# A change to a kernel

A Trainium2 kernel in Tile for eight cores. Each change is traced through the code before it is run; then its result is given, and at the end why.

## The inputs

From the reference program:

~~~python
kernel_name = 'mk_seq_postln_d1_jaxref_r8_c66989'
~~~

The reference program's inputs, by name, type and shape, before any split over the cores:

~~~text
L0_attn_x: bfloat16 [2, 1024, 128]
L0_attn_qkv_w: bfloat16 [384, 128]
L0_attn_qkv_b: bfloat16 [384]
L0_attn_out_w: bfloat16 [128, 128]
L0_attn_out_b: bfloat16 [128]
L0_ffn_ln1_weight: bfloat16 [128]
L0_ffn_ln1_bias: bfloat16 [128]
L0_ffn_ln2_weight: bfloat16 [128]
L0_ffn_ln2_bias: bfloat16 [128]
L0_ffn_qkv_weight: bfloat16 [256, 128]
L0_ffn_proj_weight: bfloat16 [128, 128]
L0_ffn_router_weight: bfloat16 [128, 8]
L0_ffn_moe_w1: bfloat16 [8, 128, 512]
L0_ffn_moe_w2: bfloat16 [8, 512, 128]
~~~

## The kernel

This version passes the check below.

~~~python
import numpy as np
import ml_dtypes
import concourse.bass as bass
import concourse.tile as tile
from concourse import mybir
from concourse.kernels.custom_comms.mesh import tile_mesh_allgather_device
F32 = mybir.dt.float32
BF16 = mybir.dt.bfloat16
ACTF = mybir.ActivationFunctionType
OP = mybir.AluOpType
AX = mybir.AxisListType
GROUPS = [list(range(8))]
EPS = 1e-5
CAP = 640.0
def input_shard_spec():
    return {}
def _slots(c):
    pair = (c & 4) | ((c & 2) ^ 2)
    quad = (c & 4) ^ 4
    return [c, c ^ 1, pair, pair + 1, quad, quad + 1, quad + 2, quad + 3]
def _tables():
    bf = ml_dtypes.bfloat16
    slopes = 0.5 ** np.arange(16, dtype=np.float64)
    idx = np.arange(128)
    eye = np.eye(128)
    upper = (idx[:, None] < idx[None, :]).astype(np.float64)
    center = eye - 1.0 / 128.0
    head = ((idx[:, None] // 8) == np.arange(16)[None, :]).astype(np.float64)
    first = np.concatenate([eye, head], axis=1).astype(bf)
    sq = np.concatenate([upper, np.ones((128, 128)), center], axis=1).astype(bf)
    dec = np.exp(-slopes[None, :, None] * np.abs(idx[:, None, None] - idx[None, None, :]))
    dec = dec.reshape(128, 2048).astype(bf)
    fq = np.stack([np.exp(-slopes[None, :] * (128 - idx[:, None])), np.exp(-slopes[None, :] * idx[:, None]), np.ones((128, 16))], axis=2)
    stat = fq.reshape(128, 48).astype(np.float32)
    per = np.zeros((8, 128, 224 + 8), np.float32)
    for c in range(8):
        f = np.zeros((128, 7, 16, 2))
        for t, j in enumerate(_slots(c)[1:]):
            if j > c:
                f[:, t, :, 0] = np.exp(-slopes[None, :] * (128 * (j - c - 1) + idx[:, None]))
            else:
                f[:, t, :, 1] = np.exp(-slopes[None, :] * (128 * (c - j) - idx[:, None]))
        per[c, :, :224] = f.reshape(128, 224)
        per[c, :, 224:232] = (np.arange(8) < c).astype(np.float32)
    return first, sq, dec, stat, per
def kernel(tc, ins, outs):
    nc = tc.nc
    out = outs[0]
    ins = {k: v[:] for k, v in ins.items()}
    x = ins["L0_attn_x"]
    first_np, sq_np, dec_np, stat_np, per_np = _tables()
    first_d = nc.inline_tensor(first_np, name="tab_first")
    sq_d = nc.inline_tensor(sq_np, name="tab_sq")
    dec_d = nc.inline_tensor(dec_np, name="tab_dec")
    stat_d = nc.inline_tensor(stat_np, name="tab_stat")
    per_d = nc.inline_tensor(per_np, name="tab_per")
    pid = nc.sync.partition_id()
    PE, ACT, DVE, POOL = (mybir.EngineType.PE, mybir.EngineType.Activation, mybir.EngineType.DVE, mybir.EngineType.Pool)
    with (
        nc.allow_non_contiguous_dma("small vectors"),
        nc.allow_low_precision("bf16 matmul operands"),
        tc.sbuf_pool(name="const", bufs=1) as cp,
        tc.sbuf_pool(name="work", bufs=2) as wp,
        tc.sbuf_pool(name="probs", bufs=4) as pp,
        tc.psum_pool(name="ps_s", bufs=2) as ps_s,
        tc.psum_pool(name="ps_a", bufs=2) as ps_a,
        tc.psum_pool(name="ps_m", bufs=2) as ps_m,
    ):
        def ct(shape, dt, name):
            return cp.tile(shape, dt, name=name)
        def wt(shape, dt, name):
            return wp.tile(shape, dt, name=name, tag=name)
        def mt(shape, dt, name):
            return ps_m.tile(shape, dt, name=name, tag="m")
        first = ct([128, 144], BF16, "first")
        nc.scalar.dma_start(out=first[:], in_=first_d[:])
        ident, head = first[:, 0:128], first[:, 128:144]
        qw_n = ct([128, 3, 128], BF16, "qw_n")
        nc.scalar.dma_start(out=qw_n[:], in_=ins["L0_attn_qkv_w"].rearrange("(a p) d -> p a d", p=128))
        qbr = ct([1, 16, 3, 8], BF16, "qbr")
        nc.scalar.dma_start(out=qbr[:].rearrange("p h e d -> p (h e d)"), in_=ins["L0_attn_qkv_b"].unsqueeze(0))
        sq = ct([128, 384], BF16, "sq")
        nc.scalar.dma_start(out=sq[:], in_=sq_d[:])
        upper, ones, center = (sq[:, i * 128:(i + 1) * 128] for i in range(3))
        c2 = (pid & 4) + 2 - (pid & 2)
        c4 = 4 - (pid & 4)
        c1 = (pid & 6) + 1 - (pid & 1)
        xo_n = [ct([128, 128], BF16, f"xo_n{b}") for b in range(2)]
        nc.sync.dma_start(out=xo_n[0][:], in_=x[0, bass.ds(pid * 128, 128), :])
        xn1 = ct([128, 2, 128], BF16, "xn1")
        nc.sync.dma_start(out=xn1[:], in_=x[:, bass.ds(c1 * 128, 128), :].rearrange("b p d -> p b d"))
        xn2 = [ct([128, 2, 128], BF16, f"xn2{b}") for b in range(2)]
        xn4 = [ct([128, 4, 128], BF16, f"xn4{b}") for b in range(2)]
        per = ct([128, 232], F32, "per")
        dec = ct([128, 2, 1024], BF16, "dec")
        for b in range(2):
            nc.sync.dma_start(out=xn2[b][:], in_=x[b, bass.ds(c2 * 128, 256), :].rearrange("(n p) d -> p n d", p=128))
            if b == 0:
                nc.sync.dma_start(out=per[:], in_=per_d[bass.ds(pid, 1)].rearrange("o p f -> (o p) f"))
                nc.sync.dma_start(out=dec[:].rearrange("p a f -> p (a f)"), in_=dec_d[:])
            nc.sync.dma_start(out=xn4[b][:], in_=x[b, bass.ds(c4 * 128, 512), :].rearrange("(n p) d -> p n d", p=128))
            if b == 0:
                nc.sync.dma_start(out=xo_n[1][:], in_=x[1, bass.ds(pid * 128, 128), :])
        stat = ct([128, 48], F32, "stat")
        nc.sync.dma_start(out=stat[:], in_=stat_d[:])
        rows = ct([4, 128], BF16, "rows")
        for r, nm in enumerate(["L0_ffn_ln1_weight", "L0_ffn_ln1_bias", "L0_ffn_ln2_weight", "L0_ffn_ln2_bias"]):
            nc.sync.dma_start(out=rows[r:r + 1, :], in_=ins[nm].unsqueeze(0))
        orow = ct([1, 128], BF16, "orow")
        nc.sync.dma_start(out=orow[:], in_=ins["L0_attn_out_b"].unsqueeze(0))
        ow_n = ct([128, 128], BF16, "ow_n")
        nc.sync.dma_start(out=ow_n[:], in_=ins["L0_attn_out_w"])
        w2_n = ct([128, 2, 128], BF16, "w2_n")
        nc.sync.dma_start(out=w2_n[:], in_=ins["L0_ffn_qkv_weight"].rearrange("(a p) d -> p a d", p=128))
        pw_n = ct([128, 128], BF16, "pw_n")
        nc.sync.dma_start(out=pw_n[:], in_=ins["L0_ffn_proj_weight"])
        rw_b = ct([128, 8], BF16, "rw_b")
        nc.sync.dma_start(out=rw_b[:], in_=ins["L0_ffn_router_weight"])
        m1 = ct([128, 8, 512], BF16, "m1")
        nc.sync.dma_start(out=m1[:], in_=ins["L0_ffn_moe_w1"].rearrange("e d f -> d e f"))
        m2 = ct([128, 8, 4, 128], BF16, "m2")
        nc.sync.dma_start(out=m2[:], in_=ins["L0_ffn_moe_w2"].rearrange("e (c p) d -> p e c d", p=128))
        fq = stat[:].rearrange("p (h s) -> p h s", s=3)
        ftab = per[:, 0:224].rearrange("p (t h s) -> p t h s", t=7, h=16)
        before = per[:, 224:232]
        xTo = [ct([128, 128], BF16, f"xTo{b}") for b in range(2)]
        xTg = [{1: ct([128, 1, 128], BF16, f"xTa{b}"), 2: ct([128, 2, 128], BF16, f"xTb{b}"), 4: ct([128, 4, 128], BF16, f"xTc{b}")} for b in range(2)]
        kTg = [{0: ct([128, 1, 128], BF16, f"kTo{b}"), 1: ct([128, 1, 128], BF16, f"kTa{b}"), 2: ct([128, 2, 128], BF16, f"kTb{b}"), 4: ct([128, 4, 128], BF16, f"kTc{b}")} for b in range(2)]
        qx = [[ct([128, 8, 128], BF16, f"qx{b}{g}") for g in range(2)] for b in range(2)]
        v0 = [ct([128, 16, 9], BF16, f"v0{b}") for b in range(2)]
        vv = [[ct([128, 16, 2, 9], BF16, f"vv{b}_{t}") for t in range(1, 8)] for b in range(2)]
        wT = ct([128, 3, 16, 8], BF16, "wT")
        wqT, wkT, wvT = (wT[:, i].rearrange("p h d -> p (h d)") for i in range(3))
        hm = ct([128, 16, 128], BF16, "hm")
        mhalf = ct([128, 1], F32, "mhalf")
        one_sq = ct([128, 128], BF16, "one_sq")
        qbp = ct([128, 3, 16, 8], BF16, "qbp")
        btm = ct([128, 128], BF16, "btm")
        fin = [ct([128, 128], BF16, f"fin{b}") for b in range(2)]
        gat = [ct([128, 8, 128], BF16, f"gat{b}") for b in range(2)]
        idf = ct([128, 128], F32, "idf")
        cenf = ct([128, 128], F32, "cenf")
        qs_ = {}
        L = {}
        acc, oo = {}, {}
        SCALE = float(1 / np.sqrt(8.0))
        def xt_of(b, k):
            return xTo[b][:].unsqueeze(1) if k == 0 else xTg[b][k][:]
        def copy(eng, dst, src):
            if eng is nc.scalar:
                nc.scalar.activation(dst, src, ACTF.Identity)
            else:
                eng.tensor_copy(dst, src)
        def load_x(b, k, eng):
            n = max(k, 1)
            src = {0: xo_n[b][:].unsqueeze(1), 1: xn1[:, b:b + 1, :], 2: xn2[b][:], 4: xn4[b][:]}[k]
            p1 = mt([128, n, 128], BF16, "ps_xt")
            for i in range(n):
                nc.tensor.transpose(p1[:, i, :], src[:, i, :], ident)
            copy(eng, xt_of(b, k), p1[:])
        def make_k(b, k, eng):
            n = max(k, 1)
            p2 = mt([128, n, 128], F32, "ps_k")
            nc.tensor.matmul(p2[:].rearrange("p n j -> p (n j)"), wkT, xt_of(b, k).rearrange("p n j -> p (n j)"), start=True, stop=True)
            copy(eng, kTg[b][k][:], p2[:])
        def make_q(b, eng):
            p3 = mt([128, 128], F32, "ps_q")
            nc.tensor.matmul(p3[:], wqT, xTo[b][:], start=True, stop=False)
            nc.tensor.matmul(p3[:], qbp[:, 0].rearrange("p h d -> p (h d)"), one_sq[:], start=False, stop=True)
            qs = qs_[b] = ct([128, 128], BF16, f"qs{b}")
            if eng is nc.scalar:
                nc.scalar.activation(qs[:], p3[:], ACTF.Identity, scale=SCALE)
            else:
                nc.vector.tensor_scalar(qs[:], p3[:], SCALE, None, op0=OP.mult)
        def make_qx(b, g, lo=0, hi=8):
            nc.vector.tensor_tensor(qx[b][g][:, lo:hi], qs_[b][:].unsqueeze(1).broadcast_to([128, hi - lo, 128]), hm[:, 8 * g + lo:8 * g + hi], op=OP.mult)
        def make_v(b, ts, eng):
            p4 = mt([128, len(ts), 16, 8], F32, "ps_v")
            for i, t in enumerate(ts):
                k = 0 if t == 0 else 1 if t == 1 else 2 if t < 4 else 4
                nc.tensor.matmul(p4[:, i].rearrange("p h d -> p (h d)"), xt_of(b, k)[:, t - k, :], wvT, start=True, stop=True)
            for i, t in enumerate(ts):
                if t == 0:
                    nc.vector.tensor_copy(v0[b][:, :, 0:8], p4[:, i])
                else:
                    eng.tensor_tensor(
                        vv[b][t - 1][:, :, :, 0:8],
                        p4[:, i].unsqueeze(2).broadcast_to([128, 16, 2, 8]),
                        ftab[:, t - 1].unsqueeze(3).broadcast_to([128, 16, 2, 8]),
                        op=OP.mult)
        def kblock(b, t):
            k = 0 if t == 0 else 1 if t == 1 else 2 if t < 4 else 4
            return kTg[b][k][:, t - k, :]
        chunks = [(0, t, g) for t in range(8) for g in range(2)] + [(1, t, g) for g in range(2) for t in range(8)]
        prob = {}
        def score(i):
            b, t, g = chunks[i]
            sp = ps_s.tile([128, 2, 512], F32, name="sp", tag="s")
            for j in range(2):
                nc.tensor.matmul(sp[:, j, :], kblock(b, t), qx[b][g][:, 4 * j:4 * j + 4, :].rearrange("p s n -> p (s n)"), start=True, stop=True)
            pr = prob[i] = pp.tile([128, 8, 128], BF16, name="pr", tag="pr")
            nc.scalar.activation(pr[:].rearrange("p h n -> p (h n)"), sp[:].rearrange("p r n -> p (r n)"), ACTF.Exp)
        def decay(i):
            b, t, g = chunks[i]
            pd = wt([128, 8, 128], BF16, "pd")
            nc.vector.tensor_mul(pd[:].rearrange("p h n -> p (h n)"), prob[i][:].rearrange("p h n -> p (h n)"), dec[:, g, :])
            prob[i] = pd
        def apply_v(i):
            b, t, g = chunks[i]
            pr = prob.pop(i)
            fresh = b not in acc
            if fresh:
                acc[b] = ps_a.tile([128, 16, 27], F32, name=f"acc{b}", tag="a")
            for hh in range(8):
                h = 8 * g + hh
                if t == 0:
                    nc.tensor.matmul(acc[b][:, h, 18:27], pr[:, hh, :], v0[b][:, h, :], start=(fresh and hh == 0), stop=False, skip_group_check=True)
                else:
                    nc.tensor.matmul(acc[b][:, h, 0:18], pr[:, hh, :], vv[b][t - 1][:, h].rearrange("p s d -> p (s d)"), start=(fresh and hh == 0), stop=(t == 7), skip_group_check=True)
        def finish_attn(b, h0, n):
            a = acc[b][:, h0:h0 + n]
            if b not in oo:
                oo[b] = ct([128, 16, 8], BF16, f"o{b}")
            t1 = wt([128, n, 3, 9], F32, f"t1_{n}")
            nc.vector.tensor_tensor(t1[:], a.rearrange("p h (s d) -> p h s d", s=3),
                                    fq[:, h0:h0 + n].unsqueeze(3).broadcast_to([128, n, 3, 9]), op=OP.mult)
            t2 = wt([128, n, 9], F32, f"t2_{n}")
            nc.vector.tensor_reduce(t2[:], t1[:].rearrange("p h s d -> p h d s"), axis=AX.X, op=OP.add)
            rc = wt([128, n, 1], F32, f"rc_{n}")
            nc.vector.reciprocal(rc[:], t2[:, :, 8:9])
            nc.vector.tensor_tensor(oo[b][:, h0:h0 + n, :], t2[:, :, 0:8], rc[:].broadcast_to([128, n, 8]), op=OP.mult)
        def late1():
            psr = mt([128, 8], BF16, "ps_rows")
            nc.tensor.transpose(psr[:, 0:4], rows[:], ident[0:4, 0:4])
            cols = ct([128, 4], F32, "cols")
            nc.vector.tensor_copy(cols[:], psr[:, 0:4])
            L["l1w"], L["l1b"], L["l2w"], L["l2b"] = (cols[:, i:i + 1] for i in range(4))
        def late_bv():
            bvp = mt([128, 1], F32, "ps_bv")
            nc.tensor.matmul(bvp[:], qbp[:, 2].rearrange("p h d -> p (h d)"), one_sq[:, 0:1], start=True, stop=True)
            bvb = L["bvb"] = ct([128, 1], BF16, "bvb")
            nc.vector.tensor_copy(bvb[:], bvp[:])
        def late2():
            p = mt([128, 4, 128], BF16, "ps_lw")
            for i, w in enumerate([ow_n[:], pw_n[:], w2_n[:, 0, :], w2_n[:, 1, :]]):
                nc.tensor.transpose(p[:, i, :], w, ident)
            lw = L["lw"] = ct([128, 4, 128], BF16, "lw")
            nc.vector.tensor_copy(lw[:], p[:])
            L["woT"] = lw[:, 0, :]
            wp = L["wpT"] = ct([128, 128], BF16, "wpTh")
            nc.gpsimd.tensor_scalar(wp[:], lw[:, 1, :], 0.5, None, op0=OP.mult)
        def scale_weights():
            w2T = L["w2T"] = L["lw"][:, 2:4, :].rearrange("p a c -> p (a c)")
            w2s = L["w2s"] = ct([128, 256], BF16, "w2s")
            nc.vector.tensor_scalar(w2s[:], w2T, L["l1w"], None, op0=OP.mult)
            bb = L["bb"] = ct([128, 128], BF16, "bb")
            nc.gpsimd.tensor_copy(bb[:], L["l1b"].broadcast_to([128, 128]))
            rwf = L["rwf"] = ct([128, 8], F32, "rwf")
            nc.gpsimd.tensor_copy(rwf[:], rw_b[:])
            rws = L["rws"] = ct([128, 8], F32, "rws")
            nc.vector.tensor_scalar(rws[:], rw_b[:], L["l2w"], None, op0=OP.mult)
            lbb = L["lbb"] = ct([128, 128], F32, "lbb")
            nc.gpsimd.tensor_copy(lbb[:], L["l2b"].broadcast_to([128, 128]))
        def late3():
            bb, w2T, w2s = L["bb"], L["w2T"], L["w2s"]
            pb = mt([128, 256], F32, "ps_b")
            nc.tensor.matmul(pb[:], bb[:], w2T, start=True, stop=True)
            b2 = L["b2"] = ct([128, 8, 4, 8], F32, "b2")
            nc.vector.tensor_copy(b2[:].rearrange("p g e d -> p (g e d)"), pb[:])
            pc = mt([128, 256], F32, "ps_c")
            nc.tensor.matmul(pc[:], center, w2s[:], start=True, stop=True)
            w2c = L["w2c"] = ct([128, 256], BF16, "w2c")
            nc.vector.tensor_copy(w2c[:], pc[:])
        def late4():
            pt = mt([1, 128], F32, "ps_t")
            nc.tensor.matmul(pt[:], L["bvb"][:], L["woT"], start=True, stop=True)
            nc.vector.tensor_tensor(btm[0:1, :], pt[:], orow[:], op=OP.add)
            rwf, rws, lbb = L["rwf"], L["rws"], L["lbb"]
            pr = mt([128, 2, 8], F32, "ps_rw")
            nc.tensor.matmul(pr[:, 0, :], cenf[:], rws[:], start=True, stop=True)
            nc.tensor.matmul(pr[:, 1, :], lbb[:], rwf[:], start=True, stop=True)
            rwc = ct([128, 2, 8], F32, "rwc")
            nc.vector.tensor_copy(rwc[:], pr[:])
            L["rwc"], L["lb"] = rwc[:, 0, :], rwc[:, 1, :]
        def var_of(src, name):
            st = wt([128, 6], F32, "st")
            nc.vector.bn_stats(st[:], src)
            mv = wt([128, 2], F32, "mv" + name)
            return st, mv
        def rsqrt(mv, name, a, c):
            ve = wt([128, 1], F32, "ve" + name)
            nc.vector.tensor_scalar(ve[:], mv[:, 1:2], a, c, op0=OP.mult, op1=OP.add)
            rs = wt([128, 1], F32, "rs" + name)
            nc.gpsimd.tensor_tensor(rs[:], ve[:], mhalf[:], op=OP.pow)
            return rs
        S_ = {0: {}, 1: {}}
        def pre_y(b):
            pyy = mt([128, 2, 128], F32, "ps_y")
            xo = xTo[b][:]
            nc.tensor.matmul(pyy[:, 0, :], xo, ident, start=True, stop=False, skip_group_check=True)
            nc.tensor.matmul(pyy[:, 0, :], one_sq[:], btm[:], start=False, stop=False, skip_group_check=True)
            nc.tensor.matmul(pyy[:, 1, :], ident, xo, start=False, stop=False, skip_group_check=True)
            nc.tensor.matmul(pyy[:, 1, :], btm[:], one_sq[:], start=False, stop=False, skip_group_check=True)
            S_[b]["py"] = pyy
        def post_attn(b):
            S = S_[b]
            late_act = nc.scalar if b == 1 else nc.vector
            p = mt([128, 128], BF16, "ps_oT")
            nc.tensor.transpose(p[:], oo[b][:].rearrange("p h d -> p (h d)"), ident)
            oT = wt([128, 128], BF16, "oT")
            nc.vector.tensor_copy(oT[:], p[:])
            yield
            pyy = S["py"]
            nc.tensor.matmul(pyy[:, 0, :], oT[:], L["woT"], start=False, stop=False, skip_group_check=True)
            nc.tensor.matmul(pyy[:, 1, :], L["woT"], oT[:], start=False, stop=True, skip_group_check=True)
            py, pyT = pyy[:, 0, :], pyy[:, 1, :]
            st, mv = var_of(py, "a")
            yT = wt([128, 128], BF16, "yT")
            nc.vector.tensor_copy(yT[:], pyT)
            nc.vector.bn_aggr(mv[:], st[:])
            rs1 = rsqrt(mv, "n", 1.0 + EPS, EPS * EPS)
            rs0 = rsqrt(mv, "a", 1.0, EPS)
            yield
            pq = mt([128, 256], F32, "ps_q2")
            nc.tensor.matmul(pq[:], yT[:], L["w2c"][:], start=True, stop=True)
            yield
            q2 = ct([128, 8, 4, 8], F32, f"q2_{b}")
            bias = L["b2"] if b == 0 else S_[0]["b2"]
            nc.vector.scalar_tensor_tensor(q2[:].rearrange("p g e d -> p (g e d)"), pq[:], rs1[:], bias[:].rearrange("p g e d -> p (g e d)"), op0=OP.mult, op1=OP.add)
            o2 = wt([128, 8, 2, 8], BF16, "o2")
            x1 = S["x1"] = ct([128, 128], F32, f"x1_{b}")
            if b == 0:
                nc.vector.tensor_scalar(o2[:], q2[:, :, 3:4, :].broadcast_to([128, 8, 2, 8]), 2.0, None, op0=OP.mult)
                nc.vector.tensor_scalar(x1[:], py, mv[:, 0:1], rs0[:], op0=OP.subtract, op1=OP.mult)
                v02 = S["v02"] = ct([128, 8, 1, 8], F32, "v02")
                nc.gpsimd.tensor_scalar(v02[:], q2[:, :, 3:4, :], 2.0, None, op0=OP.mult)
                b21 = S["b2"] = ct([128, 8, 4, 8], F32, "b21")
                nc.gpsimd.tensor_copy(b21[:, :, 0:2, :], L["b2"][:, :, 0:2, :])
                nc.gpsimd.tensor_tensor(b21[:, :, 2:4, :], L["b2"][:, :, 2:4, :], q2[:, :, 2:4, :], op=OP.subtract)
            else:
                pr2 = wt([128, 8, 2, 8], F32, "pr2")
                nc.vector.tensor_tensor(pr2[:], q2[:, :, 0:2, :], q2[:, :, 2:3, :].broadcast_to([128, 8, 2, 8]), op=OP.mult)
                vm = wt([128, 8, 1, 8], F32, "vm")
                nc.gpsimd.tensor_tensor(vm[:], q2[:, :, 3:4, :], S_[0]["v02"][:], op=OP.add)
                d = wt([128, 8, 2], F32, "d")
                nc.vector.tensor_reduce(d[:], pr2[:], axis=AX.X, op=OP.add)
                th = wt([128, 8, 2], F32, "th")
                nc.scalar.activation(th[:], d[:], ACTF.Tanh, scale=float(0.5 / np.sqrt(8.0)))
                nc.vector.tensor_scalar(x1[:], py, mv[:, 0:1], rs0[:], op0=OP.subtract, op1=OP.mult)
                yield
                tm = wt([128, 8, 2, 8], F32, "tm")
                nc.vector.tensor_tensor(tm[:], q2[:, :, 3:4, :].broadcast_to([128, 8, 2, 8]), th[:].unsqueeze(3).broadcast_to([128, 8, 2, 8]), op=OP.mult)
                nc.vector.tensor_tensor(o2[:], tm[:], vm[:].broadcast_to([128, 8, 2, 8]), op=OP.add)
            yield
            ph = mt([128, 2, 128], F32, "ps_h")
            nc.tensor.matmul(ph[:, 0, :], idf[:], x1[:], start=True, stop=False, skip_group_check=True)
            if b == 0:
                yield
            nc.tensor.matmul(ph[:, 1, :], x1[:], idf[:], start=False, stop=False, skip_group_check=True)
            p = mt([128, 128], BF16, "ps_o2T")
            nc.tensor.transpose(p[:], o2[:].rearrange("p g j d -> p (g j d)"), ident)
            o2T = wt([128, 128], BF16, "o2T")
            nc.vector.tensor_copy(o2T[:], p[:])
            yield
            nc.tensor.matmul(ph[:, 0, :], o2T[:], L["wpT"][:], start=False, stop=False, skip_group_check=True)
            nc.tensor.matmul(ph[:, 1, :], L["wpT"][:], o2T[:], start=False, stop=True, skip_group_check=True)
            hh, hhT = ph[:, 0, :], ph[:, 1, :]
            st, mv = var_of(hh, "b")
            nc.vector.bn_aggr(mv[:], st[:])
            rs = rsqrt(mv, "b", 1.0, EPS)
            hT = wt([128, 128], F32, "hT")
            copy(late_act, hT[:], hhT)
            yield
            base = S["base"] = ct([128, 128], F32, f"base_{b}")
            z = wt([128, 128], BF16, "z")
            pl = mt([128, 8], F32, "ps_l")
            nc.tensor.matmul(pl[:], hT[:], L["rwc"], start=True, stop=True)
            nc.vector.tensor_scalar(z[:], hh, mv[:, 0:1], rs[:], op0=OP.subtract, op1=OP.mult)
            if b == 0:
                nc.vector.tensor_add(base[:], hh, x1[:])
            yield
            p = mt([128, 128], BF16, "ps_zT") if b == 0 else ps_s.tile([128, 128], BF16, name="ps_zT1", tag="s")
            nc.tensor.transpose(p[:], z[:], ident)
            lg = ct([128, 8], F32, f"lg{b}")
            nc.vector.scalar_tensor_tensor(lg[:], pl[:], rs[:], L["lb"], op0=OP.mult, op1=OP.add)
            mx = wt([128, 8], F32, "mx")
            nc.vector.max(mx[:], lg[:])
            x2 = S["x2"] = ct([128, 128], BF16, f"x2_{b}")
            if b == 1:
                nc.scalar.activation(x2[:], p[:], ACTF.Identity, scale=L["l2w"], bias=L["l2b"])
            selb = wt([128, 8], BF16, "selb")
            nc.vector.tensor_scalar(selb[:], lg[:], mx[:, 1:2], None, op0=OP.is_ge)
            if b == 0:
                nc.vector.tensor_scalar(x2[:], p[:], L["l2w"], L["l2b"], op0=OP.mult, op1=OP.add)
            yield
            pc = mt([128, 2, 8], F32, "ps_cnt")
            nc.tensor.matmul(pc[:, 1, :], ones, selb[:], start=True, stop=True)
            nc.tensor.matmul(pc[:, 0, :], upper, selb[:], start=True, stop=True)
            cnt = ct([128, 8], BF16, f"cnt_{b}")
            nc.vector.tensor_copy(cnt[:], pc[:, 1, :])
            pos = ct([128, 8], F32, f"pos_{b}")
            nc.vector.tensor_copy(pos[:], pc[:, 0, :])
            ng = ct([128, 1], F32, f"ng{b}")
            nc.vector.tensor_scalar(ng[:], mx[:, 0:1], mx[:, 1:2], -0.5, op0=OP.add, op1=OP.mult)
            if b == 1:
                nc.vector.tensor_add(base[:], hh, x1[:])
            tw = ct([128, 8], F32, f"tw{b}")
            S["lg"], S["ng"] = lg, ng
            every = ct([128, 8, 8], BF16, f"every_{b}")
            tile_mesh_allgather_device(tc, every[:], cnt[:], "R p f -> S p R f", replica_groups=GROUPS)
            S["pos"], S["every"], S["tw"], S["selb"] = pos, every, tw, selb
            yield
        def gate_tanh(b):
            nc.scalar.activation(S_[b]["tw"][:], S_[b]["lg"][:], ACTF.Tanh, bias=S_[b]["ng"][:])
        def gates(b):
            S = S_[b]
            w = S["w"] = ct([128, 8], F32, f"w_{b}")
            nc.vector.tensor_scalar(w[:], S["tw"][:], 0.5, 0.5, op0=OP.mult, op1=OP.add)
            nc.vector.tensor_mul(w[:], w[:], S["selb"][:])
        def weights(b):
            S = S_[b]
            tmp = wt([128, 8, 8], F32, "rtmp")
            nc.vector.tensor_tensor(tmp[:], S["every"][:].rearrange("p r e -> p e r"), before.unsqueeze(1).broadcast_to([128, 8, 8]), op=OP.mult)
            r0 = wt([128, 8], F32, "r0")
            nc.vector.tensor_reduce(r0[:], tmp[:], axis=AX.X, op=OP.add)
            if b == 0:
                r1 = wt([128, 8], F32, "r1")
                nc.vector.tensor_reduce(r1[:], S["every"][:].rearrange("p r e -> p e r"), axis=AX.X, op=OP.add)
                lim = S["lim"] = ct([128, 8], F32, "lim")
                nc.vector.tensor_scalar(lim[:], r1[:], -1.0, CAP - 0.5, op0=OP.mult, op1=OP.add)
            else:
                lim = S_[0]["lim"]
            S["r0"], S["lim"] = r0, lim
        def weights2(b):
            S = S_[b]
            r0, lim = S["r0"], S["lim"]
            pf = wt([128, 8], F32, "pf")
            nc.vector.tensor_add(pf[:], S["pos"][:], r0[:])
            kp = wt([128, 8], F32, "kp")
            if b == 0:
                nc.vector.tensor_scalar(kp[:], pf[:], CAP, None, op0=OP.is_lt)
            else:
                nc.vector.tensor_tensor(kp[:], pf[:], lim[:], op=OP.is_lt)
            wk = S["wk"] = ct([128, 8], F32, f"wk_{b}")
            nc.vector.tensor_mul(wk[:], kp[:], S["w"][:])
        hid, up = {}, {}
        def gemm1(b, e2):
            g = ps_s.tile([128, 2, 4, 128], F32, name="g", tag="s")
            for j in range(2):
                for c in range(4):
                    nc.tensor.matmul(g[:, j, c, :], m1[:, 2 * e2 + j, 128 * c:128 * c + 128], S_[b]["x2"][:], start=True, stop=True)
            ac = hid[b, e2] = pp.tile([128, 2, 4, 128], BF16, name="ac", tag="ac")
            nc.scalar.activation(ac[:].rearrange("p j c n -> p (j c n)"), g[:].rearrange("p j c n -> p (j c n)"), ACTF.Gelu)
        def gemm2(b, e2):
            if (b, e2) == (1, 3):
                up[b, e2] = mt([128, 2, 128], F32, "ps_e1")[:]
            elif (b, e2) == (1, 2):
                up[b, e2] = ps_a.tile([128, 2, 128], F32, name="ps_e", tag="a")[:]
            elif e2 % 2 == 0:
                p = ps_a.tile([128, 4, 128], F32, name="ps_e", tag="a")
                up[b, e2], up[b, e2 + 1] = p[:, 0:2, :], p[:, 2:4, :]
            p = up[b, e2]
            for j in range(2):
                for c in range(4):
                    nc.tensor.matmul(p[:, j, :], hid[b, e2][:, j, c, :], m2[:, 2 * e2 + j, c, :], start=(c == 0), stop=(c == 3))
        def combine(b, e):
            S = S_[b]
            if e == 0:
                S["am"] = ct([128, 128], F32, f"am_{b}")
            prev = S["base"] if e == 0 else S["am"]
            nc.vector.scalar_tensor_tensor(S["am"][:], up[b, e // 2][:, e % 2, :], S["wk"][:, e:e + 1], prev[:], op0=OP.mult, op1=OP.add)
        def final_stats(b):
            am = S_[b]["am"]
            st, mv = var_of(am[:], "c")
            nc.vector.bn_aggr(mv[:], st[:])
            S_[b]["mv"], S_[b]["rs"] = mv, rsqrt(mv, "c", 1.0, EPS)
        def final_out(b):
            S = S_[b]
            nc.vector.tensor_scalar(fin[b][:], S["am"][:], S["mv"][:, 0:1], S["rs"][:], op0=OP.subtract, op1=OP.mult)
            tile_mesh_allgather_device(tc, gat[b][:], fin[b][:], "R (a n) d -> S (R a) n d", {"n": 8}, replica_groups=GROUPS)
            nc.sync.dma_start(out=out[b].rearrange("(p n) d -> p n d", n=8), in_=gat[b][:])
        def keep_warm(n):
            w = ps_s.tile([128, 512], F32, name="wps", tag="s")
            for _ in range(n):
                nc.tensor.matmul(w[:], warm[:, 0:128], warm[:], start=True, stop=True)
        with tc.manual_schedule(engines={PE, ACT, DVE, POOL}):
            warm = ct([128, 512], BF16, "warm")
            nc.vector.memset(warm[:], 0.0)
            nc.vector.memset(qbp[:], 0.0)
            nc.vector.memset(btm[:], 0.0)
            nc.gpsimd.memset(one_sq[:], 1.0)
            nc.gpsimd.memset(mhalf[:], -0.5)
            keep_warm(7)
            nc.vector.tensor_copy(hm[:, 0:8], head[:, 0:8].unsqueeze(2).broadcast_to([128, 8, 128]))
            nc.vector.tensor_copy(qbp[0:1], qbr[:].rearrange("p h e d -> p e h d"))
            nc.gpsimd.tensor_copy(hm[:, 8:16], head[:, 8:16].unsqueeze(2).broadcast_to([128, 8, 128]))
            ps = mt([128, 3, 128], BF16, "ps_qw")
            for a in range(3):
                nc.tensor.transpose(ps[:, a, :], qw_n[:, a, :], ident)
            nc.vector.tensor_copy(wT[:], ps[:].rearrange("p a c -> p (a c)").rearrange("p (h e d) -> p e h d", e=3, d=8))
            for b in range(2):
                nc.gpsimd.memset(v0[b][:, :, 8:9], 1.0)
            for b in range(2):
                for t in range(1, 8):
                    nc.gpsimd.tensor_copy(vv[b][t - 1][:, :, :, 8:9], ftab[:, t - 1].unsqueeze(3))
            nc.gpsimd.tensor_copy(idf[:], ident)
            nc.gpsimd.tensor_copy(cenf[:], center)
            load_x(0, 0, nc.scalar)
            make_q(0, nc.scalar)
            make_k(0, 0, nc.scalar)
            make_qx(0, 0, 0, 4)
            make_qx(0, 0, 4, 8)
            load_x(0, 1, nc.scalar)
            score(0)
            make_qx(0, 1)
            make_k(0, 1, nc.vector)
            chain0 = post_attn(0)
            stages = {
                0: lambda: (make_v(0, [0], nc.vector), load_x(0, 2, nc.vector)),
                1: lambda: (make_k(0, 2, nc.vector), make_v(0, [1], nc.vector), decay(0)),
                2: lambda: (load_x(0, 4, nc.vector), decay(1)),
                3: lambda: make_v(0, [2, 3], nc.vector),
                4: lambda: make_k(0, 4, nc.vector),
                5: lambda: make_v(0, [4, 5], nc.vector),
                6: lambda: make_v(0, [6, 7], nc.vector),
                7: lambda: load_x(1, 0, nc.vector),
                8: lambda: (make_k(1, 0, nc.vector), make_q(1, nc.vector)),
                9: lambda: (load_x(1, 1, nc.vector), load_x(1, 2, nc.vector), make_qx(1, 0)),
                10: lambda: (make_v(1, [0], nc.vector), make_k(1, 1, nc.vector)),
                11: lambda: (make_k(1, 2, nc.vector), late1(), make_qx(1, 1)),
                12: lambda: (load_x(1, 4, nc.vector), make_v(1, [1], nc.vector)),
                13: lambda: (make_v(1, [2, 3], nc.vector), late_bv()),
                14: lambda: make_k(1, 4, nc.vector),
                15: lambda: (late2(), make_v(1, [4, 5], nc.vector)),
                16: lambda: (make_v(1, [6, 7], nc.vector), scale_weights()),
                17: lambda: (decay(16), finish_attn(0, 0, 16)),
                18: lambda: late3(),
                19: lambda: late4(),
                20: lambda: (next(chain0), pre_y(0)),
                21: lambda: next(chain0),
                22: lambda: next(chain0),
                23: lambda: next(chain0),
                24: lambda: next(chain0),
                25: lambda: (decay(24), next(chain0)),
                26: lambda: next(chain0),
                28: lambda: next(chain0),
                29: lambda: (finish_attn(1, 0, 8), next(chain0)),
                30: lambda: (next(chain0), pre_y(1)),
            }
            ready = {}
            for i in range(32):
                ready.setdefault(i + (4 if i < 2 else 2 if chunks[i][1] == 0 else 1), []).append(i)
            for i in range(32):
                if i + 1 < 32:
                    score(i + 1)
                for j in ready.get(i, []):
                    apply_v(j)
                if i in stages:
                    stages[i]()
            apply_v(31)
            finish_attn(1, 8, 8)
            gemm1(0, 0)
            gate_tanh(0)
            gemm1(0, 1)
            chain1 = post_attn(1)
            next(chain1)
            gates(0)
            next(chain1)
            gemm1(0, 2)
            gemm2(0, 0)
            weights(0)
            next(chain1)
            gemm1(0, 3)
            gemm2(0, 1)
            next(chain1)
            next(chain1)
            gemm2(0, 2)
            gemm2(0, 3)
            next(chain1)
            weights2(0)
            next(chain1)
            keep_warm(3)
            combine(0, 0)
            combine(0, 1)
            next(chain1)
            keep_warm(1)
            next(chain1)
            combine(0, 2)
            next(chain1)
            gemm1(1, 0)
            gemm1(1, 1)
            gate_tanh(1)
            gemm1(1, 2)
            gemm1(1, 3)
            for e2 in range(4):
                gemm2(1, e2)
            for e in range(3, 8):
                combine(0, e)
            gates(1)
            weights(1)
            weights2(1)
            final_stats(0)
            combine(1, 0)
            combine(1, 1)
            final_out(0)
            for e in range(2, 8):
                combine(1, e)
            final_stats(1)
            final_out(1)
~~~

## The check

Each version is built for the chip and then run in the instruction-level simulator with its race detector on. The run must end, and the outputs must be finite and agree with the reference within bounds. A version can fail by a data race, a semaphore race, a deadlock, NaN or inf, wrong values, a read of memory that it has not written, or a refusal by the build. The simulator fills memory that was never written with NaN and refuses most reads of bytes that still belong to an earlier tile. Tile gives a tile its slot at its first write; tiles of one tag take their slots in the order in which the code first writes them, while other ready work may be reordered; a deadlock over slots is found when the kernel is built.

## Change 1, to the kernel above

~~~diff
--- before.py
+++ after.py
@@ -179,6 +179,10 @@
             for i, t in enumerate(ts):
                 k = 0 if t == 0 else 1 if t == 1 else 2 if t < 4 else 4
                 nc.tensor.matmul(p4[:, i].rearrange("p h d -> p (h d)"), xt_of(b, k)[:, t - k, :], wvT, start=True, stop=True)
+            if eng is nc.gpsimd:
+                vf = wt([128, 2, 16, 8], F32, "vf")
+                nc.vector.tensor_copy(vf[:, 0:len(ts)], p4[:])
+                p4 = vf
             for i, t in enumerate(ts):
                 if t == 0:
                     nc.vector.tensor_copy(v0[b][:, :, 0:8], p4[:, i])
@@ -221,11 +225,16 @@
             a = acc[b][:, h0:h0 + n]
             if b not in oo:
                 oo[b] = ct([128, 16, 8], BF16, f"o{b}")
-            t1 = wt([128, n, 3, 9], F32, f"t1_{n}")
-            nc.vector.tensor_tensor(t1[:], a.rearrange("p h (s d) -> p h s d", s=3),
-                                    fq[:, h0:h0 + n].unsqueeze(3).broadcast_to([128, n, 3, 9]), op=OP.mult)
+            k = 2 if n == 16 else 3
+            t1 = wt([128, n, k, 9], F32, f"t1_{n}")
+            nc.vector.tensor_tensor(t1[:], a[:, :, 0:9 * k].rearrange("p h (s d) -> p h s d", s=k),
+                                    fq[:, h0:h0 + n, 0:k].unsqueeze(3).broadcast_to([128, n, k, 9]), op=OP.mult)
             t2 = wt([128, n, 9], F32, f"t2_{n}")
-            nc.vector.tensor_reduce(t2[:], t1[:].rearrange("p h s d -> p h d s"), axis=AX.X, op=OP.add)
+            if n == 16:
+                nc.vector.tensor_add(t2[:], t1[:, :, 0, :], a[:, :, 18:27])
+                nc.vector.tensor_add(t2[:], t2[:], t1[:, :, 1, :])
+            else:
+                nc.vector.tensor_reduce(t2[:], t1[:].rearrange("p h s d -> p h d s"), axis=AX.X, op=OP.add)
             rc = wt([128, n, 1], F32, f"rc_{n}")
             nc.vector.reciprocal(rc[:], t2[:, :, 8:9])
             nc.vector.tensor_tensor(oo[b][:, h0:h0 + n, :], t2[:, :, 0:8], rc[:].broadcast_to([128, n, 8]), op=OP.mult)
@@ -392,6 +401,9 @@
             nc.vector.tensor_scalar(selb[:], lg[:], mx[:, 1:2], None, op0=OP.is_ge)
             if b == 0:
                 nc.vector.tensor_scalar(x2[:], p[:], L["l2w"], L["l2b"], op0=OP.mult, op1=OP.add)
+            ng = ct([128, 1], F32, f"ng{b}")
+            nc.vector.tensor_scalar(ng[:], mx[:, 0:1], mx[:, 1:2], -0.5, op0=OP.add, op1=OP.mult)
+            S["lg"], S["ng"] = lg, ng
             yield
             pc = mt([128, 2, 8], F32, "ps_cnt")
             nc.tensor.matmul(pc[:, 1, :], ones, selb[:], start=True, stop=True)
@@ -400,18 +412,15 @@
             nc.vector.tensor_copy(cnt[:], pc[:, 1, :])
             pos = ct([128, 8], F32, f"pos_{b}")
             nc.vector.tensor_copy(pos[:], pc[:, 0, :])
-            ng = ct([128, 1], F32, f"ng{b}")
-            nc.vector.tensor_scalar(ng[:], mx[:, 0:1], mx[:, 1:2], -0.5, op0=OP.add, op1=OP.mult)
             if b == 1:
                 nc.vector.tensor_add(base[:], hh, x1[:])
-            tw = ct([128, 8], F32, f"tw{b}")
-            S["lg"], S["ng"] = lg, ng
             every = ct([128, 8, 8], BF16, f"every_{b}")
             tile_mesh_allgather_device(tc, every[:], cnt[:], "R p f -> S p R f", replica_groups=GROUPS)
-            S["pos"], S["every"], S["tw"], S["selb"] = pos, every, tw, selb
+            S["pos"], S["every"], S["selb"] = pos, every, selb
             yield
         def gate_tanh(b):
-            nc.scalar.activation(S_[b]["tw"][:], S_[b]["lg"][:], ACTF.Tanh, bias=S_[b]["ng"][:])
+            tw = S_[b]["tw"] = ct([128, 8], F32, f"tw{b}")
+            nc.scalar.activation(tw[:], S_[b]["lg"][:], ACTF.Tanh, bias=S_[b]["ng"][:])
         def gates(b):
             S = S_[b]
             w = S["w"] = ct([128, 8], F32, f"w_{b}")
@@ -466,9 +475,16 @@
         def combine(b, e):
             S = S_[b]
             if e == 0:
-                S["am"] = ct([128, 128], F32, f"am_{b}")
-            prev = S["base"] if e == 0 else S["am"]
-            nc.vector.scalar_tensor_tensor(S["am"][:], up[b, e // 2][:, e % 2, :], S["wk"][:, e:e + 1], prev[:], op0=OP.mult, op1=OP.add)
+                S["am"], S["an"] = ct([128, 128], F32, f"am_{b}"), ct([128, 128], F32, f"an_{b}")
+            src, w = up[b, e // 2][:, e % 2, :], S["wk"][:, e:e + 1]
+            if e == 1:
+                nc.vector.tensor_scalar(S["an"][:], src, w, None, op0=OP.mult)
+                return
+            dst = S["an"] if e in (3, 5) else S["am"]
+            prev = S["base"] if e == 0 else dst
+            nc.vector.scalar_tensor_tensor(dst[:], src, w, prev[:], op0=OP.mult, op1=OP.add)
+            if e == 5:
+                nc.vector.tensor_add(S["am"][:], S["am"][:], S["an"][:])
         def final_stats(b):
             am = S_[b]["am"]
             st, mv = var_of(am[:], "c")
@@ -490,7 +506,7 @@
             nc.vector.memset(btm[:], 0.0)
             nc.gpsimd.memset(one_sq[:], 1.0)
             nc.gpsimd.memset(mhalf[:], -0.5)
-            keep_warm(7)
+            keep_warm(6)
             nc.vector.tensor_copy(hm[:, 0:8], head[:, 0:8].unsqueeze(2).broadcast_to([128, 8, 128]))
             nc.vector.tensor_copy(qbp[0:1], qbr[:].rearrange("p h e d -> p e h d"))
             nc.gpsimd.tensor_copy(hm[:, 8:16], head[:, 8:16].unsqueeze(2).broadcast_to([128, 8, 128]))
@@ -515,6 +531,7 @@
             make_qx(0, 1)
             make_k(0, 1, nc.vector)
             chain0 = post_attn(0)
+            V1 = nc.vector
             stages = {
                 0: lambda: (make_v(0, [0], nc.vector), load_x(0, 2, nc.vector)),
                 1: lambda: (make_k(0, 2, nc.vector), make_v(0, [1], nc.vector), decay(0)),
@@ -523,33 +540,33 @@
                 4: lambda: make_k(0, 4, nc.vector),
                 5: lambda: make_v(0, [4, 5], nc.vector),
                 6: lambda: make_v(0, [6, 7], nc.vector),
-                7: lambda: load_x(1, 0, nc.vector),
+                7: lambda: (load_x(1, 0, nc.vector), late1()),
                 8: lambda: (make_k(1, 0, nc.vector), make_q(1, nc.vector)),
                 9: lambda: (load_x(1, 1, nc.vector), load_x(1, 2, nc.vector), make_qx(1, 0)),
                 10: lambda: (make_v(1, [0], nc.vector), make_k(1, 1, nc.vector)),
-                11: lambda: (make_k(1, 2, nc.vector), late1(), make_qx(1, 1)),
-                12: lambda: (load_x(1, 4, nc.vector), make_v(1, [1], nc.vector)),
-                13: lambda: (make_v(1, [2, 3], nc.vector), late_bv()),
+                11: lambda: (make_k(1, 2, nc.vector), late_bv(), make_qx(1, 1)),
+                12: lambda: (late2(), load_x(1, 4, nc.vector)),
+                13: lambda: (make_v(1, [1], V1), scale_weights()),
                 14: lambda: make_k(1, 4, nc.vector),
-                15: lambda: (late2(), make_v(1, [4, 5], nc.vector)),
-                16: lambda: (make_v(1, [6, 7], nc.vector), scale_weights()),
-                17: lambda: (decay(16), finish_attn(0, 0, 16)),
-                18: lambda: late3(),
-                19: lambda: late4(),
-                20: lambda: (next(chain0), pre_y(0)),
-                21: lambda: next(chain0),
+                15: lambda: late3(),
+                16: lambda: (late4(), make_v(1, [2, 3], V1)),
+                17: lambda: (finish_attn(0, 0, 16), decay(16)),
+                18: lambda: make_v(1, [4, 5], V1),
+                19: lambda: (next(chain0), pre_y(0)),
+                20: lambda: next(chain0),
+                21: lambda: (next(chain0), make_v(1, [6, 7], V1)),
                 22: lambda: next(chain0),
                 23: lambda: next(chain0),
                 24: lambda: next(chain0),
-                25: lambda: (decay(24), next(chain0)),
-                26: lambda: next(chain0),
-                28: lambda: next(chain0),
-                29: lambda: (finish_attn(1, 0, 8), next(chain0)),
-                30: lambda: (next(chain0), pre_y(1)),
+                25: lambda: (next(chain0), decay(24)),
+                27: lambda: next(chain0),
+                28: lambda: (next(chain0), finish_attn(1, 0, 8)),
+                29: lambda: next(chain0),
+                30: lambda: pre_y(1),
             }
             ready = {}
             for i in range(32):
-                ready.setdefault(i + (4 if i < 2 else 2 if chunks[i][1] == 0 else 1), []).append(i)
+                ready.setdefault(i + (4 if chunks[i][1] == 0 else 1), []).append(i)
             for i in range(32):
                 if i + 1 < 32:
                     score(i + 1)
@@ -564,34 +581,31 @@
             gemm1(0, 1)
             chain1 = post_attn(1)
             next(chain1)
+            gemm1(0, 2)
             gates(0)
             next(chain1)
-            gemm1(0, 2)
+            weights(0)
+            next(chain1)
+            gemm1(0, 3)
             gemm2(0, 0)
-            weights(0)
-            next(chain1)
-            gemm1(0, 3)
+            next(chain1)
+            next(chain1)
             gemm2(0, 1)
-            next(chain1)
-            next(chain1)
             gemm2(0, 2)
+            next(chain1)
+            weights2(0)
+            next(chain1)
             gemm2(0, 3)
-            next(chain1)
-            weights2(0)
-            next(chain1)
-            keep_warm(3)
             combine(0, 0)
             combine(0, 1)
             next(chain1)
             keep_warm(1)
             next(chain1)
+            gate_tanh(1)
             combine(0, 2)
             next(chain1)
-            gemm1(1, 0)
-            gemm1(1, 1)
-            gate_tanh(1)
-            gemm1(1, 2)
-            gemm1(1, 3)
+            for e2 in range(4):
+                gemm1(1, e2)
             for e2 in range(4):
                 gemm2(1, e2)
             for e in range(3, 8):
@@ -599,11 +613,11 @@
             gates(1)
             weights(1)
             weights2(1)
+            for e in range(6):
+                combine(1, e)
             final_stats(0)
-            combine(1, 0)
-            combine(1, 1)
-            final_out(0)
-            for e in range(2, 8):
+            for e in range(6, 8):
                 combine(1, e)
             final_stats(1)
+            final_out(0)
             final_out(1)
~~~

### Trace

**Step 1, the diff in order.**
- `make_v`: new branch for `eng is nc.gpsimd`, with work tile `vf`.
- `finish_attn`: for n = 16, t1 becomes [128,16,2,9] and the reduce becomes two `tensor_add`s that read acc columns 18:27.
- `post_attn`: `ng` and `S["lg"]` move one yield earlier. `tw` is now made in `gate_tanh`.
- `combine`: second accumulator `an_{b}`.
- `keep_warm(7)` becomes 6.
- `stages`: late1, late_bv, late2, late3, late4, scale_weights, make_v(1, ...) and the chain0 steps are moved. This touches PSUM tag "m", bufs=2.
- `ready`: delay 4 for every t == 0 chunk. This touches tags "pr", "pd" and the acc bank.
- Tail: gemm1, gemm2, gate_tanh, combine and final_out are reordered. This touches tags "s", "a", "ac", "m".

**Step 2, `vf`.** `V1 = nc.vector`, and every listed make_v call passes V1 or nc.vector, so the new branch never runs.

**Step 3, finish_attn.** Are the operands legal? `tensor_add(t2, t1[:, :, 0, :], a[:, :, 18:27])` has one SBUF and one PSUM input. The Trainium skill (PSUM page) allows VectorE at most one tensor input from PSUM, which holds here. The third fq column is `np.ones((128, 16))`, so leaving that block unmultiplied gives the same sum. The n = 8 path has k = 3, the old form.

**Step 4, ng and tw.** `gate_tanh(1)` comes after the ninth `next(chain1)`. That segment, up to the yield before ps_cnt, writes lg and ng and sets S["lg"] and S["ng"]. `gates(0)` follows `gate_tanh(0)`, which sets S["tw"]; `gates(1)` follows `gate_tanh(1)`. No name is read early.

**Step 5, combine.** am gets e = 0, 2, 4. an gets 1 (plain write), 3, 5. At e = 5 an is added into am, then 6 and 7 go to am. Base and all eight terms are counted once. The loop over `range(6)` followed by 6 and 7 keeps that order for b = 1.

**Step 6, the ready delays.** Chunk 16 is applied at i = 20 and chunk 24 at i = 28. The first applied chunk for b = 1 is now 17, at i = 18, with start on hh = 0. Acc is 16·27·4 = 1728 bytes, one bank. That start clears the bank's bits, so chunk 16's later start=False write to columns 18:27 overwrites clear elements. Values hold.
Slots: pr of chunk 20, scored at i = 19, can take chunk 16's slot, released by decay(16) at stage 17. Chunk 28, scored at i = 27, can take chunk 24's slot, released by decay(24) at stage 25. pd has two slots: decay(16) reuses pd 0, consumed at i = 4.
finish_attn(1,0,8) at stage 28 follows chunk 23, applied at i = 24.

**Step 7, make_v against its readers.** vv[1] t = 1 is made at stage 13 and applied at i = 18. t = 2, 3 are made at 16 and applied at 19, 20. t = 4, 5 are made at 18 and applied at 21, 22. t = 6, 7 are made at 21 and applied at 23, 24. Program order is right. The slots are a separate matter.

**Step 8, the late helpers.** late1 at 7 gives l1w before scale_weights at 13. late_bv at 11 and late2 at 12 give bvb and woT before late4 at 16. btm is written at 16, before pre_y(0) at 19. w2c from 15 precedes its use at 21. Every producer comes first.

**Step 9, tag "m" with chain0.** `ps_m` has bufs=2 and every mt tile has tag "m". How many are live at once from stage 19?
- Stage 19: first next takes ps_oT, freed by the oT copy. Then `pre_y(0)` takes ps_y.
- Stage 20: second next adds into ps_y, reads it with bn_stats, and copies pyT. ps_y stays live, since for b = 0 the fourth segment still has `nc.vector.tensor_scalar(x1[:], py, ...)`.
- Stage 21: third next runs `pq = mt([128, 256], F32, "ps_q2")` and its matmul, then yields. pq is read only by `scalar_tensor_tensor(q2..., pq[:], ...)` in the fourth segment. Two slots are held.
- Still stage 21, next in the tuple: `make_v(1, [6, 7], V1)` runs `p4 = mt(...)`, a third "m" tile first written by a matmul.
- Stage 22: fourth next issues q2 and then x1, the releases of pq and ps_y.

Can p4 get a slot? A slot opens at the earliest after q2 on VectorE. The VectorE order in the code is: two vv multiplies of make_v at stage 21, each reading p4, then q2 at stage 22. So the p4 matmul waits for q2's release, q2 stands behind the vv multiplies, and those need the p4 matmul. This is a cycle.

**Step 10, could a reorder open the cycle?** q2 does not depend on p4, so a scheduler free to lift q2 would escape. The code is inside `tc.manual_schedule(engines={PE, ACT, DVE, POOL})`, which names both PE and DVE. Its body is not printed; its name and its engine list indicate that the written order holds there. VectorE itself is strict FIFO by the Trainium skill's TensorE page, so nothing passes the vv multiplies at run time either. Before the change, no mt call stood between the third and fourth segments: stage 22 was only `next(chain0)` and stage 23 the next one.

**Step 11, the rest of "m".** At stage 18 make_v is alone. The b = 0 ps_zT takes the slot that base freed in the eighth segment. In chain1, ph and pl fill two slots and ps_zT1 goes to tag "s". pc reuses pl's slot, freed by lg. ps_e1 comes after base(1) frees ph. None of these exceeds two.

**Step 12, the tail.** There are ten next(chain1) calls against ten yields. Four ac slots: gemm2(0,0..3) all precede gemm1(1,0) on PE. In tag "a", gemm2(1,0) waits for combine(0,0..3), whose VectorE predecessors need only earlier PE work; gemm2(1,2) waits for combine(0,4..7). mvc and rsc each have two slots for b = 0 and 1, so delaying final_out(0) past final_stats(1) fits.

**Step 13, weighing.** One fault was found: three live tiles on the two-slot tag "m" at stage 21, with the release queued behind the consumer of the waiting tile. It does not depend on timing as long as the written VectorE order is kept. Deadlocks over slots are found at build, before any value can be compared. The forecast is a deadlock on ps_v of `make_v(1, [6, 7], V1)`; the only doubt is the unseen body of manual_schedule.

Verdict before the run: it deadlocks (chance of passing: 5 in 100).

### Result

The version deadlocked.

~~~text
concourse.bass_interp.DeadlockException: Deadlock detected!
Tile ps_v_728 (needed by I-729, InstMatmult from kernel.py::181) is waiting for a slot of tag 'm' of pool 'ps_m' (bufs=2); all of that tag's slots are held by ps_q2_726, ps_y_671.
If the tiles on a line above must be live at the same time, raise bufs= for their tag or give some of them another tag.
Core 0, ins I-730, InstMatmult from kernel.py::181 deadlocked waiting for instruction I-729, InstMatmult from kernel.py::181 to start in instruction I-730
Core 0, ins I-731, InstTensorTensor from kernel.py::190 deadlocked waiting for instruction I-730, InstMatmult from kernel.py::181 to complete in instruction I-731
Core 0, ins I-731, InstTensorTensor from kernel.py::190 deadlocked waiting for instruction I-729, InstMatmult from kernel.py::181 to complete in instruction I-731
Core 0, ins I-732, InstTensorTensor from kernel.py::190 deadlocked waiting for instruction I-731, InstTensorTensor from kernel.py::190 to start in instruction I-732
Core 0, ins I-734, InstMatmult from kernel.py::204 deadlocked waiting for instruction I-730, InstMatmult from kernel.py::181 to start in instruction I-734
Core 0, ins I-735, InstMatmult from kernel.py::204 deadlocked waiting for instruction I-734, InstMatmult from kernel.py::204 to start in instruction I-735
Core 0, ins I-737, InstActivation from kernel.py::206 deadlocked waiting for instruction I-735, InstMatmult from kernel.py::204 to complete in instruction I-737
Core 0, ins I-737, InstActivation from kernel.py::206 deadlocked waiting for instruction I-734, InstMatmult
~~~

## Trying a fix

Step 9 found this: ps_v_728 is p4 of `make_v(1, [6, 7], V1)` at stage 21, held off by ps_q2_726 and ps_y_671; I-731 and I-732 are its vv multiplies. A repair must issue and drain p4 before pq is first written.

~~~diff
--- before.py
+++ after.py
@@ -555,5 +555,5 @@
                 19: lambda: (next(chain0), pre_y(0)),
                 20: lambda: next(chain0),
-                21: lambda: (next(chain0), make_v(1, [6, 7], V1)),
+                21: lambda: (make_v(1, [6, 7], V1), next(chain0)),
                 22: lambda: next(chain0),
                 23: lambda: next(chain0),
~~~

At stage 21 only ps_y is live, so p4 takes the slot that the oT copy freed. Its two vv multiplies wait only for earlier work and free it for pq; q2 and x1 follow at stage 22. The values are still ready for chunk 22, applied at i = 23. No tile or space is added. The remaining risk is a later fault that the deadlock hid, in the reordered tail or the adjacent final gathers; the recount finds none. Chance of passing: 90 in 100.

The patched version passed the check.

The run confirms that the one-line swap builds and agrees with the reference within bounds in the simulator; the patched version was not run on a chip. It cures the fault: the new order frees `p4` by work that does not wait for `q2`. It gives up the head start of the `pq` matmul over make_v. "A repair must issue and drain p4 before pq is first written" is too strong: stage 22, behind its `next(chain0)`, would also serve chunk 22.

## Why change 1 failed

The rule comes from the message and `bufs=2`: a third live tile of one tag waits for a slot, and a cycle arises when the release of every held slot is queued behind that tile's first write or its consumers. Before the change no mt call stood between the third and fourth segments of `chain0`, so `pq` and `ps_y` could fill both slots without keeping any other tile from one.

On a chip. The build stops while the instructions are being ordered, so no program exists and nothing reaches a chip.

The trace in hindsight. The forecast was right. Step 9 decided it, by counting live `m` tiles segment by segment and finding q2 queued behind the vv multiplies.

Step 10 rested on the unprinted body of `tc.manual_schedule`. The message supports its reading: the score matmul I-734 (line 204), which writes a tile of tag "s" and not p4, waits for I-730 to start. The printed part of the message ends before any line about q2, so q2's place behind the vv multiplies is read from the code. Step 1 is loose in one phrase: only the first of the two `tensor_add`s reads acc columns 18:27. The trace named no second fault. The patched version keeps the other changed lines, so its run also supports the delayed `ready` entries and the reordered tail (steps 6, 11, 12), though no run tested them alone.

To carry over. When a helper that takes a tile is moved under a manual schedule, count the live tiles of its tag at that point. If they fill every slot, check that at least one slot is released by work that is queued behind neither the new tile's first write nor its consumers.
